# A change to a kernel

A Trainium2 kernel in raw Bass. Each change is traced through the code before it is run; then its result is given, and at the end why.

## The inputs

From the reference program:

~~~python
kernel_name = 'mk_hybrid_d2_jaxref_r8_174a96'
~~~

The reference program's inputs, by name, type and shape:

~~~text
L0_attn_a_x: float32 [2, 1024, 128]
L0_attn_a_Wq: float32 [1024, 128]
L0_attn_a_Wk: float32 [256, 128]
L0_attn_a_Wv: float32 [256, 128]
L0_attn_a_Wo: float32 [128, 1024]
L0_attn_a_qA: float32 [8, 128]
L0_attn_a_qB: float32 [1024, 8]
L0_attn_a_kA: float32 [8, 128]
L0_attn_a_kB: float32 [256, 8]
L0_attn_a_vA: float32 [8, 128]
L0_attn_a_vB: float32 [256, 8]
L0_attn_a_oA: float32 [8, 1024]
L0_attn_a_oB: float32 [128, 8]
L0_attn_b_Wq: float32 [128, 128]
L0_attn_b_bq: float32 [128]
L0_attn_b_Wk: float32 [128, 128]
L0_attn_b_bk: float32 [128]
L0_attn_b_Wv: float32 [128, 128]
L0_attn_b_bv: float32 [128]
L0_attn_b_Wo: float32 [128, 128]
L0_attn_b_bo: float32 [128]
L0_ffn_gate_query: float32 [16, 128]
L0_ffn_log_temp: float32 []
L0_ffn_w1: float32 [16, 128, 512]
L0_ffn_b1: float32 [16, 512]
L0_ffn_w2: float32 [16, 512, 128]
L0_ffn_b2: float32 [16, 128]
L1_attn_a_Wq: float32 [128, 128]
L1_attn_a_Wk: float32 [128, 128]
L1_attn_a_Wv: float32 [128, 128]
L1_attn_a_Wo: float32 [128, 128]
L1_attn_b_time_decay: float32 [128]
L1_attn_b_time_first: float32 [128]
L1_attn_b_time_mix_k: float32 [1, 1, 128]
L1_attn_b_time_mix_v: float32 [1, 1, 128]
L1_attn_b_time_mix_r: float32 [1, 1, 128]
L1_attn_b_W_key: float32 [128, 128]
L1_attn_b_W_value: float32 [128, 128]
L1_attn_b_W_receptance: float32 [128, 128]
L1_attn_b_W_output: float32 [128, 128]
L1_ffn_ln1_w: float32 [128]
L1_ffn_c_attn_w: float32 [128, 384]
L1_ffn_c_proj_w: float32 [128, 128]
L1_ffn_ln2_w: float32 [128]
L1_ffn_router_w: float32 [128, 8]
L1_ffn_w1: float32 [128, 2048]
L1_ffn_w2: float32 [2048, 128]
~~~

## The kernel

This version passes the check below. Parts that the changes do not touch are left out, as marked.

~~~python
from contextlib import ExitStack, contextmanager
import concourse.bass as bass
from concourse import mybir
import numpy as np
F32 = mybir.dt.float32
U32 = mybir.dt.uint32
BF16 = mybir.dt.bfloat16
F32R = mybir.dt.float32r
ALU = mybir.AluOpType
ACT = mybir.ActivationFunctionType
AX = mybir.AxisListType.X
P = 128
B, T = 2, 1024
NT = T // P
TT = B * NT
N = B * T
HALF = 512
MASKED = -1.0e30
NQ, NKV, HD, RANK = 16, 4, 64, 8
REP = NQ // NKV
LORA_SCALE = 16 / RANK
NH, HD8 = 16, 8
L0B_SCALE = 1.0 / np.sqrt(HD8 * 2.0) / 1.5
E0, DFF0, CAP, SINK = 16, 512, 32, 6
LN_SERIES = 0.01
E1, F1, TOPK = 8, 256, 2
# ... lines 27 to 33 stand in the diff
        if self.names[name] > 1:
            name = f"{name}_{self.names[name]}"
        return self.ctx.enter_context(self.nc.sbuf_tensor(name, shape, dt))
@contextmanager
def phase(S, n_sems):
    sems = S.pool[:n_sems]
    with S.nc.Block() as block:
        yield block, sems
    nums = [s.num for s in sems]
    S.nc.multi_engine_barrier(list(S.nc.engines), sems_to_clear=range(min(nums), max(nums) + 1))
class Chain:
    def __init__(self, eng, sem):
        self.eng, self.sem, self.n = eng, sem, 0
    def mark(self, ins):
        self.n += 1
        ins.then_inc(self.sem, 1)
        return self.n
    def wait(self):
        self.eng.wait_ge(self.sem, self.n)
    def link(self, ins):
        self.mark(ins)
        self.wait()
def load(S, pairs):
    with phase(S, 1) as (block, (landed,)):
        @block.sync
        def _(sp):
            for dst, src in pairs:
                sp.dma_start(dst, src).then_inc(landed, 16)
            sp.wait_ge(landed, 16 * len(pairs))
def layer_norm(S, src, wcol=None):
# ... lines 64 to 89 left out
        def _(act):
            act.wait_ge(var_ready, 1)
            act.activation(S.rstd[:], S.rstd[:], ACT.Sqrt).then_inc(std_ready, 1)
            for g in range(TT // 4):
                act.wait_ge(tp_ready, g + 1)
                act.activation(S.XTf[:, g * HALF:(g + 1) * HALF], S.PS[:, g % 2, :], ACT.Copy,
                               scale=1.0 if wcol is None else wcol).then_inc(tp_read, 1)
class Unit:
    def __init__(self, chains, dst, bias=None, add_scale=None, rows=P, func=None, scale=None):
        self.chains, self.dst, self.bias, self.add_scale, self.rows = chains, dst, bias, add_scale, rows
        self.func, self.scale = func, scale
def products(S, units):
    on_dve = [u.add_scale is not None or (n % 2 == 0 and u.func is None) for n, u in enumerate(units)]
    before = [sum(on_dve[:n + 1]) for n in range(len(units))]
    def used(u):
        return max(sl.stop for sl, _ in u.chains)
    with phase(S, 3) as (block, (bank_ready, dve_read, act_read)):
# ... lines 107 to 119 left out
        def _(dve):
            for n, u in enumerate(units):
# ... lines 122 to 124 left out
                bank = S.PS[0:u.rows, n % 4, 0:used(u)]
                if u.add_scale is not None:
                    dve.scalar_tensor_tensor(u.dst, bank, u.add_scale, u.dst, ALU.mult, ALU.add).then_inc(dve_read, 1)
                elif u.scale is not None:
                    dve.tensor_scalar(u.dst, bank, u.scale, None, ALU.mult).then_inc(dve_read, 1)
                elif u.bias is not None:
                    dve.tensor_scalar(u.dst, bank, u.bias, None, ALU.add).then_inc(dve_read, 1)
                else:
                    dve.tensor_copy(u.dst, bank).then_inc(dve_read, 1)
        @block.scalar
        def _(act):
            for n, u in enumerate(units):
# ... lines 137 to 139 left out
                bank = S.PS[0:u.rows, n % 4, 0:used(u)]
                act.activation(u.dst, bank, u.func or (ACT.Identity if u.bias is not None else ACT.Copy),
                               bias=u.bias if u.bias is not None else 0.0,
                               scale=u.scale if u.scale is not None else 1.0).then_inc(act_read, 1)
def channel_units(S, w, dst, src=None, bias=None, func=None, scale=None):
    src = S.XTf if src is None else src
    return [Unit([(slice(0, HALF), [(w, src[:, n * HALF:(n + 1) * HALF])])], dst[:, n * HALF:(n + 1) * HALF],
                 bias=bias, func=func, scale=scale) for n in range(N // HALF)]
def token_units(S, w, dst, src=None, bias_row=None, add_scale=None):
    src = S.XTf if src is None else src
    units = []
# ... lines 151 to 160 left out
def units_of(nk):
    out = []
    for side in range(2):
        js = range(4 * side, 4 * side + 4)
# ... lines 165 to 209 stand in the diff
                if h >= BUFS:
                    sp.wait_ge(cols_ready, (h - BUFS + 1) * nu)
                F.load(sp, h, loaded[h % BUFS])
            for h in range(min(BUFS, nh)):
                load_head(h)
            for h in range(nh):
                if lead:
                    load_c(h)
                    if BUFS <= h + 2 < nh:
                        load_head(h + 2)
                elif h + BUFS < nh:
# ... lines 221 to 272 stand in the diff
                        if tri == "window":
# ... lines 274 to 333 stand in the diff
                for what, h, i in events:
                    if what == "cols":
# ... lines 336 to 365 stand in the diff
                         skip_group_check=True)
    def cols_mm(self, pe, h, kt, out, q0, q1, stop):
        S = self.S
# ... lines 369 to 414 stand in the diff
                    act.activation(S.parts[:, n % 2, i, :], xb, ACT.Copy).then_inc(part_done, 1)
        @block.vector
        def _(dve):
            for n, (x, dst, b) in enumerate(chunks):
                xb = split_b(x)[:, b, :]
                for i in range(2):
                    dve.wait_ge(part_done, 3 * n + i + 1)
                    dve.tensor_tensor(xb, xb, S.parts[:, n % 2, i, :], ALU.subtract).then_inc(rest_done, 1)
        @block.sync
        def _(sp):
# ... lines 425 to 451 stand in the diff
        return pe.matmul(out, q, self.Kl[:, c0:c1], start=False, stop=stop, skip_group_check=True)
    def cols_mm(self, pe, h, kt, out, q0, q1, stop):
        q = self.S.Qw[:, h, q0:q1]
        pe.matmul(out, self.Kh[:, kt * P:(kt + 1) * P], q, start=True, stop=False, skip_group_check=True)
# ... lines 456 to 485 stand in the diff
        wo, oa, ob = S.sb("l0a_wo", [P, 2, P]), S.sb("l0a_oa", [RANK, 2 * P]), S.sb("l0a_ob", [RANK, P])
        OT = S.sb("l0a_ot", [P, 2, T])
        cosT, sinT = S.sb("l0a_cos", [P, T]), S.sb("l0a_sin", [P, T])
        t_cos, t_sin = S.sb("l0a_tc", [P, 2, HALF]), S.sb("l0a_ts", [P, 2, HALF])
        t_sum, t_hi = S.sb("l0a_sum", [P, 2, HALF]), S.sb("l0a_hi", [P, 2, HALF], F32R)
        load(S, [(la[:], D["l0a_la"]), (ob[:], D["l0a_ob"]), (cosT[:], D["rope_cos"]), (sinT[:], D["rope_sin"])])
        with S.nc.Fori(0, B) as b:
            with phase(S, 1) as (block, (set_up,)):
                @block.gpsimd
# ... lines 495 to 500 stand in the diff
                        (slice(0, 256), [(la[:, 1, :], lb[:, 512:768])], W[:, 512:768]),
                        (slice(0, 128), [(la[:, 2, :], lb[:, 768:896])], W[:, 768:896]),
                        (slice(0, 128), [(oa[:, 0:P], ob[:])], wo[:, 0, :]),
                        (slice(0, 128), [(oa[:, P:2 * P], ob[:])], wo[:, 1, :])]
# ... lines 505 to 510 left out
                units = []
# ... lines 512 to 518 left out
                units = []
# ... lines 520 to 525 left out
        S.ctx = outer
def rope_project(S, x, jobs, cosT, sinT, t_cos, t_sin, t_sum, t_hi):
    units = [(job, n) for job in jobs for n in range(T // HALF)]
    with phase(S, 6) as (block, (bank_ready, bank_read, summed, hi_done, lo_done, copied)):
# ... lines 530 to 538 left out
        def _(dve):
            def low(u):
                (w, ws, scale, targets), n = units[u]
                dve.wait_ge(hi_done, u + 1)
                for i, (ch, hi, lo) in enumerate(targets):
                    ins = dve.scalar_tensor_tensor(lo[:, n * HALF:(n + 1) * HALF], t_sum[ch, u % 2, :], scale,
# ... lines 545 to 574 left out
def moe_l0(S, D):
    with ExitStack() as ctx:
        outer, S.ctx = S.ctx, ctx
        tA, dA = S.sb("snk_t", [P, NT, B * E0]), S.sb("snk_d", [P, NT, B * E0])
        R = B * E0
# ... lines 580 to 582 left out
        nmB, sB, lB, vB, nvB = (S.sb(f"snk_b{x}", [R, 1]) for x in ("nm", "s", "l", "v", "nv"))
# ... lines 584 to 597 left out
        PS = S.PS
# ... lines 599 to 763 left out
                def _(dve):
                    dve.wait_ge(landed, 16 * 13)
                    dve.wait_ge(eo_ready, 4)
                    for b in range(B):
                        dve.tensor_tensor(EO[:, b, eq, :], PS[:, 2 + b, 0:P], b2[:], ALU.add).then_inc(eo_read, 1)
        units = []
# ... lines 770 to 777 left out
        S.ctx = outer
def attention_l0b(S, D):
    with ExitStack() as ctx:
        outer, S.ctx = S.ctx, ctx
        Q, K, V, OT = (S.sb(f"l0b_{x}", [P, N]) for x in "qkvo")
# ... lines 783 to 789 left out
            def _(pool):
                for i, t in enumerate((Q, K)):
                    pool.tensor_tensor(sq[:, i, :], t[:], t[:], ALU.mult).then_inc(squared, 1)
# ... lines 793 to 801 left out
            def _(act):
                for i in range(2):
                    act.wait_ge(summed, i + 1)
                    act.activation(sq[:, i, :], S.PS[:, 4 * i:4 * i + 4, :].rearrange("p a c -> p (a c)"),
                                   ACT.Sqrt).then_inc(rooted, 1)
# ... lines 807 to 817 left out
        S.ctx = outer
def attention_l1a(S, D):
    with ExitStack() as ctx:
        outer, S.ctx = S.ctx, ctx
        Q, K, V, OT = (S.sb(f"l1a_{x}", [P, N]) for x in "qkvo")
# ... lines 823 to 827 left out
        S.ctx = outer
def block_l1(S, D):
    with ExitStack() as ctx:
        outer, S.ctx = S.ctx, ctx
# ... lines 832 to 834 left out
            def _(dve):
                dve.tensor_copy(Y[:], S.XN[:]).then_inc(copied, 1)
        layer_norm(S, Y, wcol=S.ln1[:])
# ... lines 838 to 845 left out
        S.ctx = ctx
        layer_norm(S, Y, wcol=S.ln2[:])
# ... lines 848 to 850 left out
            def _(dve):
                dve.tensor_tensor(S.X[:], S.X[:], Y[:], ALU.add).then_inc(added, 1)
        S.ctx = outer
def moe_l1(S, D, Y):
    lo, ex = S.sb("rt_l", [P, TT, E1]), S.sb("rt_e", [P, TT, E1])
    mx, sm = S.sb("rt_m", [P, TT]), S.sb("rt_s", [P, TT])
# ... lines 857 to 860 left out
    PS = S.PS
# ... lines 862 to 864 left out
        def _(pe):
            for t in range(TT):
                m = pe.matmul(psr[:, t, :], S.XTf[:, t * P:(t + 1) * P], S.w["router"], start=True, stop=True)
            m.then_inc(routed, 1)
        @block.scalar
        def _(act):
            act.wait_ge(shifted, 1)
            act.activation(ex[:], lo[:], ACT.Exp).then_inc(exped, 1)
# ... lines 873 to 902 left out
            def _(sp):
                sp.dma_start(W1[:], D["l1f_w1"][ep]).then_inc(landed, 16)
                sp.dma_start(W2[:], D["l1f_w2"][ep].rearrange("(f p) c -> p f c", p=P)).then_inc(landed, 16)
                sp.wait_ge(landed, 32)
# ... lines 907 to 927 left out
            def _(act):
                for u in range(16):
                    f, n = divmod(u, 4)
                    act.wait_ge(h_ready, u + 1)
                    act.activation(H[:, f, n * HALF:(n + 1) * HALF], PS[:, u % 4, :], ACT.Gelu).then_inc(gelu_done, 1)
# ... lines 933 to 944 left out
def rwkv(S, D):
    with ExitStack() as ctx:
        outer, S.ctx = S.ctx, ctx
# ... lines 948 to 950 left out
        K, V, R = (S.sb(f"rw_{x}", [P, N]) for x in "kvr")
# ... lines 952 to 967 left out
            def _(act):
                act.activation(wdec[:], S.tdecay[:], ACT.Exp).then_inc(to_act, 1)
        for i, (name, dst) in enumerate((("k", K), ("v", V), ("r", R))):
            with phase(S, 1) as (block, (done,)):
                @block.vector
                def _(dve):
                    ch = Chain(dve, done)
                    ch.link(dve.tensor_scalar(mixb, Xs[:, :, 1:T1], S.tmix[:, i:i + 1], None, ALU.mult))
                    dve.scalar_tensor_tensor(mixb, Xs[:, :, 0:T], om[:, i:i + 1], mixb, ALU.mult, ALU.add)
            products(S, channel_units(S, S.w["rwkv"][name], dst, src=mix, func=ACT.Sigmoid if name == "r" else None))
        u = S.tfirst[:]
        with phase(S, 3) as (block, (dve_done, exp_in, exp_out)):
# ... lines 980 to 1012 left out
            def _(act):
                for b in range(B):
                    for i, x in enumerate((A, Bc, A2, B2)):
                        act.wait_ge(exp_in, 4 * b + i + 1)
                        xb = split_b(x)[:, b, :]
                        act.activation(xb, xb, ACT.Exp).then_inc(exp_out, 1)
        products(S, token_units(S, S.w["rwkv"]["o"], S.X, src=K, add_scale=1.0))
        S.ctx = outer
SQUARES = ["l0b_q", "l0b_k", "l0b_v", "l0b_o", "l1a_q", "l1a_k", "l1a_v", "l1a_o", "c_proj",
           "rw_k", "rw_v", "rw_r", "rw_o"]
def program(nc, D, out, layers=range(8)):
    with ExitStack() as ctx:
        S = Stage(nc, ctx)
        S.X, S.XN = S.sb("x_res", [P, TT, P]), S.sb("x_norm", [P, TT, P])
        S.XTf = S.sb("x_norm_t", [P, N])
        S.stats, S.mv, S.rstd = S.sb("ln_stats", [P, TT, 6]), S.sb("ln_mv", [P, TT, 2]), S.sb("ln_rstd", [P, TT])
        S.PS = ctx.enter_context(nc.psum_tensor("psum_banks", [P, 8, HALF], F32))
# ... lines 1030 to 1038 stand in the diff
               "c_attn": c_attn[:], "c_proj": squares["c_proj"][:], "router": router[:],
               "rwkv": {x: squares[f"rw_{x}"][:] for x in "kvro"}}
        S.bq, S.bk = S.sb("bq", [P, 1]), S.sb("bk", [P, 1])
# ... lines 1042 to 1059 stand in the diff
            stages[n](S, D)
        with phase(S, 1) as (block, (stored,)):
            @block.sync
            def _(sp):
                sp.dma_start(out.rearrange("(t p) c -> p t c", p=P), S.X[:]).then_inc(stored, 16)
                sp.wait_ge(stored, 16)
def layouts(i):
    f = np.float32
    D = {"x": i["L0_attn_a_x"].reshape(N, P)}
    tr = np.transpose
    half = np.concatenate([np.arange(0, HD, 2), np.arange(1, HD, 2)])
    swap = np.concatenate([half[HD // 2:], half[:HD // 2]])
    cols = []
    for g in range(NKV):
        q, k, v = [], [], []
        for pair in range(2):
# ... lines 1076 to 1083 left out
        return np.stack([np.concatenate([tr(q[c[0]]), tr(k[c[1]]), tr(v[c[2]])], axis=1) for c in cols])
# ... lines 1085 to 1093 left out
        D[n] = tr(i[src]) if src else i["L1_ffn_c_proj_w"]
# ... lines 1095 to 1103 left out
    D["l0f_b1"] = tr(i["L0_ffn_b1"].reshape(4, 4, 4, P), (0, 3, 1, 2))
    D["l0f_b2"] = i["L0_ffn_b2"].reshape(4, 4, P)
# ... lines 1106 to 1124 stand in the diff
    D["rope_cos"], D["rope_sin"] = np.concatenate([c] * 4), np.concatenate([-s, s] * 2)
    return {n: np.ascontiguousarray(a) for n, a in D.items()}
# ... lines 1127 to 1131 left out
    D = {n: nc.dram_tensor(f"in_{n}", a.shape, mybir.dt.from_np(a.dtype), kind="ExternalInput").ap()
         for n, a in arrays.items()}
# ... lines 1134 to 1137 left out
~~~

## The check

Each version is built for the chip and then run in the instruction-level simulator with its race detector on. The run must end, and the outputs must be finite and agree with the reference within bounds. A version can fail by a data race, a semaphore race, a deadlock, NaN or inf, wrong values, a read of memory that it has not written, or a refusal by the build. The simulator fills memory that was never written with NaN and refuses most reads of bytes that still belong to an earlier tile.

## Change 1, to the kernel above

~~~diff
--- before.py
+++ after.py
@@ -27,7 +27,7 @@
 class Stage:
     def __init__(self, nc, ctx):
         self.nc, self.ctx = nc, ctx
-        self.pool = [ctx.enter_context(nc.semaphore(f"stage_sem{n}")) for n in range(24)]
+        self.pool = [ctx.enter_context(nc.semaphore(f"stage_sem{n}")) for n in range(26)]
         self.names = {}
     def sb(self, name, shape, dt=F32):
         self.names[name] = self.names.get(name, 0) + 1
@@ -165,45 +165,79 @@
         for kt in range(nk(js[-1])):
             out.append((side, kt, P * next(n for n, j in enumerate(js) if nk(j) > kt)))
     return out
-def schedule(nh, nk, lead, group):
-    nu = len(units_of(nk))
-    L = max(nu, 10)
-    spots = [j * (L - 4) // 8 for j in range(NT)] + [L - 1]
-    at = [[] for _ in range((nh + lead) * L + 8)]
+def row_groups(nk):
+    if nk(NT - 1) == 1:
+        return [(0, 1, 2, 3), (4, 5, 6, 7)]
+    return [(j,) for pair in zip(range(NT - 1, 3, -1), range(4)) for j in pair]
+def schedule(nh, nk, lead, group, row_sums):
+    units, groups = units_of(nk), row_groups(nk)
+    L = max(len(units), 6)
+    behind = (2 * L + 2 if len(groups) < NT else L + L // 2 + 1) if lead else 0
+    at = [[] for _ in range(nh * L + behind + 8)]
+    if lead:
+        for h in range(nh):
+            for r in range(len(groups)):
+                spot = h * L + r * (L - 2) // len(groups)
+                at[spot].append(("rows", h, r))
+                if row_sums:
+                    at[spot + 1].append(("row_sum", h, r))
+            at[spot + (2 if row_sums else 0)].append(("parts", h, 0))
+            at[h * L + (L - 1 if len(groups) < NT else L + 2)].append(("turn", h, 0))
     for h in range(nh):
-        if lead:
-            for j, spot in enumerate(spots):
-                at[h * L + spot].append(("rows", h, j) if j < NT else ("turn", h, 0))
-    for h in range(nh):
-        g0 = (h + lead) * L
-        for u, (side, kt, c0) in enumerate(units_of(nk)):
+        g0 = h * L + behind
+        for u, (side, kt, c0) in enumerate(units):
             at[g0 + u].insert(0, ("cols", h, u))
-            at[g0 + u + 2].append(("values", h, u))
+            at[g0 + u + 1].append(("split", h, u))
+            at[g0 + u + 3].append(("values_hi", h, u))
+            at[g0 + u + 4].append(("values_lo", h, u))
             if (h + 1) % group == 0 and kt == nk(4 * side + 3) - 1:
-                at[g0 + u + 3].append(("sums", h, side))
-                at[g0 + u + 5].append(("spread", h, side))
-                at[g0 + u + 6].append(("divide", h, side))
+                if row_sums:
+                    at[g0 + u + 3].append(("spread", h, side))
+                at[g0 + u + 5].append(("divide", h, side))
     return at
 def attention(S, F, nh, nk, tri, use_max):
-    units = units_of(nk)
-    nu, lead, PS = len(units), (2 if use_max else 0), S.PS
-    at = schedule(nh, nk, lead, F.group)
-    BUFS = 4
-    with phase(S, 22) as (block, sems):
-        (v_ready, rows_ready, max_done, split_done, c_split, c_turned, c_copied, cols_ready, exp_done, pv_done,
-         inv_ready, o_copied, spread_done, divided) = sems[:14]
-        loaded, c_loaded = sems[14:18], sems[18:22]
-        def rows_bank(m, w):
-            return PS[:, 2 * (m % 2):2 * (m % 2) + 2, :].rearrange("p a c -> p (a c)")[:, 0:w]
+    units, groups = units_of(nk), row_groups(nk)
+    nu, nr, lead, PS = len(units), len(groups), use_max, S.PS
+    at = schedule(nh, nk, lead, F.group, F.row_sums)
+    BUFS, BUFP = 4, S.Pt.shape[1]
+    with phase(S, 26) as (block, sems):
+        (v_step, rows_ready, max_done, split_done, c_split, c_turned, c_copied, cols_ready, exp_done, hi_act, hi_dve,
+         lo_pool, lo_dve, pv_done, div_step, divided, row_summed, spread_done) = sems[:18]
+        loaded, c_loaded = sems[18:22], sems[22:26]
+        def dve_has(U, every):
+            return every and U % every == every - 1
+        def wait_part(eng, U, every, usual, dve):
+            n = (U + 1) // every if every else 0
+            if dve_has(U, every):
+                eng.wait_ge(dve, n)
+            else:
+                eng.wait_ge(usual, U + 1 - n)
+        def hi_made(eng, U):
+            wait_part(eng, U, F.hi_every, hi_act, hi_dve)
+        def lo_made(eng, U):
+            wait_part(eng, U, F.lo_every, lo_pool, lo_dve)
+        def lo_part(eng, U, c0, done):
+            hi_made(eng, U)
+            eng.wait_ge(exp_done, U + 1)
+            if U >= BUFP:
+                eng.wait_ge(pv_done, U - BUFP + 1)
+            b = U % BUFP
+            eng.tensor_tensor(S.Pl[:, b, c0:HALF], S.Pt[:, b, c0:HALF], S.Ph[:, b, c0:HALF].bitcast(F32),
+                              ALU.subtract).then_inc(done, 1)
+        banks = (4, 5) if lead else (0, 1, 2, 3, 4, 5)
+        turns = [e for events in at for e in events if e[0] in ("rows", "turn", "spread")]
+        turn_of = {e: m for m, e in enumerate(turns)}
+        def rows_bank(e, w):
+            m = turn_of[e] % 2
+            return PS[:, 2 * m:2 * m + 2, :].rearrange("p a c -> p (a c)")[:, 0:w]
         def c_psum(h):
-            return rows_bank(9 * h + 8, 64)[0:3 * NT, :].bitcast(BF16)
+            return rows_bank(("turn", h, 0), 64)[0:F.parts_rows, :].bitcast(BF16)
         @block.sync
         def _(sp):
             def load_c(h):
                 sp.wait_ge(c_copied, h + 1)
-                for i in range(3):
-                    sp.dma_start(F.c_rows(h)[i:i + 1, :],
-                                 S.ct[NT * i:NT * (i + 1), h % 2, :]).then_inc(c_loaded[h % BUFS], 16)
+                for i, rows in enumerate(F.c_rows(h)):
+                    sp.dma_start(rows, S.ct[24 * i:24 * (i + 1), h % 2, :]).then_inc(c_loaded[h % BUFS], 16)
             def load_head(h):
                 if not F.n_load:
                     return
@@ -221,52 +255,66 @@
                     load_head(h + BUFS)
         @block.gpsimd
         def _(pool):
-            for h in range(F.n_values):
-                if h >= 2:
-                    pool.wait_ge(pv_done, (h - 1) * nu)
-                F.prepare_v(pool, h).then_inc(v_ready, 1)
+            def values(h):
+                if h < F.n_values:
+                    if h >= F.v_bufs:
+                        pool.wait_ge(pv_done, (h - F.v_bufs + 1) * nu)
+                    F.prepare_v(pool, h, v_step)
+            values(0)
+            values(1)
+            for events in at:
+                for what, h, i in events:
+                    U = h * nu + i
+                    if what == "split" and not dve_has(U, F.lo_every):
+                        lo_part(pool, U, units[i][2], lo_pool)
+                    elif what == "values_lo" and i == nu - 1:
+                        values(h + 2)
         @block.tensor
         def _(pe):
             def head_loaded(h):
                 if F.n_load:
                     pe.wait_ge(loaded[h % BUFS], 16 * F.n_load * (h // BUFS + 1))
-            def rows_free(m):
-                if m >= 2:
-                    h, j = divmod(m - 2, 9)
-                    if j < NT:
-                        pe.wait_ge(max_done, h * NT + j + 1)
+            def rows_free(e):
+                if turn_of[e] >= 2:
+                    what, h, r = turns[turn_of[e] - 2]
+                    if what == "rows" and F.row_sums:
+                        pe.wait_ge(row_summed, h * nr + r + 1)
+                    elif what == "rows":
+                        pe.wait_ge(max_done, h * nr + r + 1)
+                    elif what == "spread":
+                        pe.wait_ge(divided, 2 * h + r + 1)
                     else:
                         pe.wait_ge(c_copied, h + 1)
             for events in at:
                 for what, h, i in events:
                     if what == "rows":
-                        m = 9 * h + i
                         if i == 0:
                             head_loaded(h)
-                        rows_free(m)
-                        w = nk(i) * P
-                        for c0 in range(0, w, HALF):
-                            c1 = min(c0 + HALF, w)
-                            hidden = tri is not None and c1 == w
-                            bank = rows_bank(m, c1)
-                            ins = F.rows_mm(pe, h, i, bank[:, c0:c1], c0, c1, not hidden)
-                            if hidden:
-                                ins = pe.matmul(bank[:, w - P:w], S.ident_b[:], S.tri_q[:], start=False, stop=True,
-                                                skip_group_check=True)
+                        rows_free((what, h, i))
+                        for n, j in enumerate(groups[i]):
+                            w = nk(j) * P
+                            for c0 in range(0, w, HALF):
+                                c1 = min(c0 + HALF, w)
+                                hidden = tri is not None and c1 == w
+                                bank = rows_bank((what, h, i), n * P + c1)[:, n * P:]
+                                ins = F.rows_mm(pe, h, j, bank[:, c0:c1], c0, c1, not hidden)
+                                if hidden:
+                                    ins = pe.matmul(bank[:, w - P:w], S.ident_b[:], S.tri_q[:], start=False, stop=True,
+                                                    skip_group_check=True)
                         ins.then_inc(rows_ready, 1)
                     elif what == "turn":
-                        rows_free(9 * h + 8)
+                        rows_free((what, h, i))
                         pe.wait_ge(c_split, h + 1)
-                        pe.transpose(c_psum(h), S.cs[:, h % 2, :, :].rearrange("p a j -> p (a j)"),
+                        pe.transpose(c_psum(h), S.cs[:, h % 2, 0:F.parts_rows // NT, :].rearrange("p a j -> p (a j)"),
                                      S.ident_b[:]).then_inc(c_turned, 1)
                     elif what == "cols":
                         side, kt, c0 = units[i]
                         U = h * nu + i
-                        if U >= 2:
-                            pe.wait_ge(exp_done, U - 1)
+                        if U >= len(banks):
+                            pe.wait_ge(exp_done, U - len(banks) + 1)
                         if i == 0:
                             if lead:
-                                pe.wait_ge(c_loaded[h % BUFS], 48 * (h // BUFS + 1))
+                                pe.wait_ge(c_loaded[h % BUFS], 16 * F.n_c * (h // BUFS + 1))
                             else:
                                 head_loaded(h)
                         hid = None
@@ -274,60 +322,80 @@
                             hid = (slice(0, HALF), S.tri_k[:])
                         elif tri == "diag" and 4 * side <= kt < 4 * side + 4:
                             hid = (slice(c0, c0 + P), S.tri_k[:, 0:P])
-                        bank = PS[:, 4 + U % 2, :]
+                        bank = PS[:, banks[U % len(banks)], :]
                         ins = F.cols_mm(pe, h, kt, bank[:, c0:HALF], side * HALF + c0, (side + 1) * HALF, hid is None)
                         if hid is not None:
                             ins = pe.matmul(bank[:, hid[0]], S.ident_b[:], hid[1], start=False, stop=True,
                                             skip_group_check=True)
                         ins.then_inc(cols_ready, 1)
-                    elif what == "values":
+                    elif what == "spread":
+                        rows_free((what, h, i))
+                        F.spread(pe, h, i, rows_bank((what, h, i), HALF)).then_inc(spread_done, 1)
+                    elif what == "values_hi":
                         side, kt, c0 = units[i]
                         U = h * nu + i
-                        pe.wait_ge(exp_done, U + 1)
+                        hi_made(pe, U)
                         if i == 0 and h < F.n_values:
-                            pe.wait_ge(v_ready, h + 1)
+                            pe.wait_ge(v_step, F.v_steps * (h + 1))
                         if h % F.group == 0 and kt == 0 and h >= F.group:
                             pe.wait_ge(divided, 2 * (h // F.group - 1) + side + 1)
-                        pe.matmul(PS[:, 6 + side, c0:HALF], F.v_tile(h, kt), S.Pt[:, U % 4, c0:HALF],
-                                  start=h % F.group == 0 and kt == 0,
-                                  stop=(h + 1) % F.group == 0 and kt == nk(4 * side + 3) - 1,
+                        pe.matmul(PS[0:F.m, 6 + side, c0:HALF], F.v_tile(h, kt), S.Ph[:, U % BUFP, c0:HALF],
+                                  start=h % F.group == 0 and kt == 0, stop=False, skip_group_check=True)
+                    elif what == "values_lo":
+                        side, kt, c0 = units[i]
+                        U = h * nu + i
+                        lo_made(pe, U)
+                        pe.matmul(PS[0:F.m, 6 + side, c0:HALF], F.v_tile(h, kt), S.Pl[:, U % BUFP, c0:HALF],
+                                  start=False, stop=(h + 1) % F.group == 0 and kt == nk(4 * side + 3) - 1,
                                   skip_group_check=True).then_inc(pv_done, 1)
-                    elif what == "spread" and F.spread:
-                        n = 2 * (h // F.group) + i
-                        pe.wait_ge(inv_ready, n + 1)
-                        pe.wait_ge(o_copied, n + 1)
-                        F.spread(pe, h, i).then_inc(spread_done, 1)
         @block.vector
         def _(dve):
             own = Chain(dve, split_done)
+            def three_parts(x, out, last):
+                own.link(dve.tensor_copy(out[:, 0, :], x))
+                own.link(dve.tensor_tensor(x, x, out[:, 0, :], ALU.subtract))
+                own.link(dve.tensor_copy(out[:, 1, :], x))
+                own.link(dve.tensor_tensor(x, x, out[:, 1, :], ALU.subtract))
+                ins = dve.tensor_copy(out[:, 2, :], x)
+                if last:
+                    ins.then_inc(c_split, 1)
             for events in at:
                 for what, h, i in events:
                     if what == "rows":
-                        dve.wait_ge(rows_ready, h * NT + i + 1)
-                        dve.tensor_reduce(S.nmax[:, h % 2, i:i + 1], rows_bank(9 * h + i, nk(i) * P), AX, ALU.max,
-                                          negate=True).then_inc(max_done, 1)
-                        if i == NT - 1:
-                            dve.wait_ge(max_done, (h + 1) * NT)
-                            nm, cs = S.nmax[:, h % 2, :], S.cs[:, h % 2]
-                            own.link(dve.tensor_copy(cs[:, 0, :], nm))
-                            own.link(dve.tensor_tensor(nm, nm, cs[:, 0, :], ALU.subtract))
-                            own.link(dve.tensor_copy(cs[:, 1, :], nm))
-                            own.link(dve.tensor_tensor(nm, nm, cs[:, 1, :], ALU.subtract))
-                            dve.tensor_copy(cs[:, 2, :], nm).then_inc(c_split, 1)
+                        js = groups[i]
+                        w = nk(js[0]) * P
+                        dve.wait_ge(rows_ready, h * nr + i + 1)
+                        dve.tensor_reduce(S.nmax[:, h % 2, js[0]:js[-1] + 1],
+                                          rows_bank((what, h, i), len(js) * w).rearrange("p (j k) -> p j k", k=w), AX,
+                                          ALU.max, negate=True).then_inc(max_done, 1)
+                    elif what == "parts":
+                        dve.wait_ge(max_done, (h + 1) * nr)
+                        three_parts(S.nmax[:, h % 2, :], S.cs[:, h % 2, 0:3], not F.row_sums)
+                        if F.row_sums:
+                            dve.wait_ge(row_summed, (h + 1) * nr)
+                            own.link(dve.reciprocal(S.rsum[:, h % 2, :], S.rsum[:, h % 2, :]))
+                            three_parts(S.rsum[:, h % 2, :], S.cs[:, h % 2, 3:6], True)
                     elif what == "turn":
                         dve.wait_ge(c_turned, h + 1)
                         if h >= 2:
-                            dve.wait_ge(c_loaded[(h - 2) % BUFS], 48 * ((h - 2) // BUFS + 1))
-                        dve.tensor_copy(S.ct[:, h % 2, :], c_psum(h)).then_inc(c_copied, 1)
-                    elif what == "sums":
+                            dve.wait_ge(c_loaded[(h - 2) % BUFS], 16 * F.n_c * ((h - 2) // BUFS + 1))
+                        dve.tensor_copy(S.ct[0:F.parts_rows, h % 2, :], c_psum(h)).then_inc(c_copied, 1)
+                    elif what == "split":
+                        U, c0 = h * nu + i, units[i][2]
+                        if dve_has(U, F.hi_every):
+                            dve.wait_ge(exp_done, U + 1)
+                            if U >= BUFP:
+                                dve.wait_ge(pv_done, U - BUFP + 1)
+                            dve.tensor_copy(S.Ph[:, U % BUFP, c0:HALF], S.Pt[:, U % BUFP, c0:HALF]).then_inc(hi_dve, 1)
+                        if dve_has(U, F.lo_every):
+                            lo_part(dve, U, c0, lo_dve)
+                    elif what == "divide":
                         dve.wait_ge(pv_done, h * nu + last_unit(units, i) + 1)
-                        F.sums(dve, h, i).then_inc(inv_ready, 1)
-                    elif what == "divide":
-                        n = 2 * (h // F.group) + i
-                        dve.wait_ge(inv_ready, n + 1)
-                        if F.spread:
-                            dve.wait_ge(spread_done, n + 1)
-                        F.divide(dve, h, i).then_inc(divided, 1)
+                        if F.row_sums:
+                            dve.wait_ge(spread_done, 2 * h + i + 1)
+                            F.divide(dve, h, i, div_step, divided, rows_bank(("spread", h, i), HALF))
+                        else:
+                            F.divide(dve, h, i, div_step, divided)
         @block.scalar
         def _(act):
             for events in at:
@@ -336,30 +404,36 @@
                         side, kt, c0 = units[i]
                         U = h * nu + i
                         act.wait_ge(cols_ready, U + 1)
-                        if U >= 4:
-                            act.wait_ge(pv_done, U - 3)
-                        act.activation(S.Pt[:, U % 4, c0:HALF], PS[:, 4 + U % 2, c0:HALF], ACT.Exp).then_inc(exp_done, 1)
-                    elif what == "sums" and F.spread:
-                        act.wait_ge(pv_done, h * nu + last_unit(units, i) + 1)
-                        n = 2 * (h // F.group) + i
-                        if n >= 2:
-                            act.wait_ge(divided, n - 1)
-                        F.copy_out(act, h, i).then_inc(o_copied, 1)
+                        if U >= BUFP:
+                            act.wait_ge(pv_done, U - BUFP + 1)
+                        b, bank = U % BUFP, PS[:, banks[U % len(banks)], c0:HALF]
+                        if not dve_has(U, F.hi_every):
+                            act.activation(S.Ph[:, b, c0:HALF], bank, ACT.Exp).then_inc(hi_act, 1)
+                        act.activation(S.Pt[:, b, c0:HALF], bank, ACT.Exp).then_inc(exp_done, 1)
+                    elif what == "row_sum":
+                        j = groups[i][0]
+                        act.wait_ge(max_done, h * nr + i + 1)
+                        if i == 0 and h >= 2:
+                            act.wait_ge(c_turned, h - 1)
+                        if h or i:
+                            act.wait_ge(row_summed, h * nr + i)
+                        act.activation(S.idle[:], rows_bank(("rows", h, i), T), ACT.Exp, bias=S.nmax[:, h % 2, j:j + 1],
+                                       accum_out=S.rsum[:, h % 2, j:j + 1]).then_inc(row_summed, 1)
 def last_unit(units, side):
     return max(u for u, x in enumerate(units) if x[0] == side)
 class NarrowHeads:
-    group, n_load, n_values = 8, 6, 16
-    def __init__(self, S, parts, b, V, OT):
-        self.S, self.parts, self.b, self.V, self.OT = S, parts, b, V, OT
+    group, n_load, n_values, v_bufs, v_steps, m = 4, 4, 16, 4, 1, 96
+    row_sums, parts_rows, n_c = False, 3 * NT, 1
+    def __init__(self, S, parts, b, OT, use_max):
+        self.hi_every, self.lo_every = (0, 3) if use_max else (2, 2)
+        self.S, self.parts, self.b, self.OT = S, parts, b, OT
     def load(self, sp, h, sem):
         qp, kp = self.parts
-        own = slice(HD8 * h, HD8 * (h + 1))
         for i in range(3):
-            rows = slice(24 * i, 24 * (i + 1))
-            q = qp[own, i, self.b, :].unsqueeze(0).to_broadcast([3, HD8, T])
-            k = kp[own, :, self.b, :].rearrange("r j t -> j r t")
-            sp.dma_start(self.S.Qst[rows, h % 4, :], q).then_inc(sem, 16)
-            sp.dma_start(self.S.Kst[rows, h % 4, :], k).then_inc(sem, 16)
+            sp.dma_start(self.S.Qst[24 * i:24 * (i + 1), h % 4, :],
+                         qp[h, i, :, self.b, :].unsqueeze(0).to_broadcast([3, HD8, T])).then_inc(sem, 16)
+        sp.dma_start(self.S.Kst[0:72, h % 4, :],
+                     kp[h, :, :, self.b, :].rearrange("j r t -> (j r) t").unsqueeze(0).to_broadcast([3, 24, T])).then_inc(sem, 16)
     def rows_mm(self, pe, h, j, out, c0, c1, stop):
         S = self.S
         return pe.matmul(out, S.Qst[0:96, h % 4, j * P:(j + 1) * P], S.Kst[0:96, h % 4, c0:c1], start=True, stop=stop,
@@ -369,46 +443,51 @@
         return pe.matmul(out, S.Kst[:, h % 4, kt * P:(kt + 1) * P], S.Qst[:, h % 4, q0:q1], start=True, stop=stop,
                          skip_group_check=True)
     def c_rows(self, h):
-        return self.S.Qst[96:99, h % 4, :]
-    def prepare_v(self, pool, h):
-        S = self.S
-        v0, s0 = (0, 64) if h < 8 else (64, 0)
-        mask = S.rowmask[:, h, :, :]
-        pool.tensor_tensor(S.Vm[:, h % 2, :, v0:v0 + 64], self.V[:, self.b, :, v0:v0 + 64],
-                           mask[:, :, v0:v0 + 64].to_broadcast([P, NT, 64]), ALU.mult)
-        return pool.tensor_copy(S.Vm[:, h % 2, :, s0:s0 + 64], mask[:, :, s0:s0 + 64].to_broadcast([P, NT, 64]))
+        return [self.S.Qst[96:99, h % 4, :]]
+    def prepare_v(self, pool, h, step):
+        S, c = self.S, HD8 * (h % 4)
+        to = S.Vm[:, h % 4, :, 0:64].rearrange("p t (i c) -> p t i c", i=2)[:, :, :, c:c + HD8]
+        pool.tensor_copy(to, S.Vs[:, self.b, :, :, HD8 * h:HD8 * (h + 1)]).then_inc(step, 1)
     def v_tile(self, h, kt):
-        return self.S.Vm[:, h % 2, kt, :]
-    def halves(self, h):
-        return (slice(0, 64), slice(64, 72)) if h < 8 else (slice(64, 128), slice(0, 8))
-    def sums(self, dve, h, side):
-        ch, sm = self.halves(h)
-        return dve.reciprocal(self.S.Rs[sm, side, :], self.S.PS[sm, 6 + side, :])
-    def copy_out(self, act, h, side):
-        ch, sm = self.halves(h)
-        return act.activation(self.S.Ou[ch, side, :], self.S.PS[ch, 6 + side, :], ACT.Copy)
-    def spread(self, pe, h, side):
-        ch, sm = self.halves(h)
-        return pe.matmul(self.S.PS[ch, 6 + side, :], self.S.sel[sm, ch], self.S.Rs[sm, side, :], start=True, stop=True)
-    def divide(self, dve, h, side):
-        ch, sm = self.halves(h)
-        return dve.tensor_tensor(self.OT[ch, self.b, side * HALF:(side + 1) * HALF], self.S.Ou[ch, side, :],
-                                 self.S.PS[ch, 6 + side, :], ALU.mult)
-def split_heads(S, jobs):
+        return self.S.Vm[:, h % 4, kt, :]
+    def divide(self, dve, h, side, step, divided):
+        S, g = self.S, h // 4
+        n, cols, ch = 2 * g + side, slice(side * HALF, (side + 1) * HALF), slice(32 * g, 32 * (g + 1))
+        bank = S.PS[:, 6 + side, :]
+        dve.tensor_copy(S.Ou[ch, side, :], bank[32:64, :]).then_inc(step, 1)
+        dve.tensor_copy(S.Rs[ch, side, :], bank[64:96, :]).then_inc(step, 1)
+        done = 2 * n + (n == NH // 2 - 1)
+        dve.wait_ge(step, done + 1)
+        dve.tensor_tensor(S.Ou[ch, side, :], bank[0:32, :], S.Ou[ch, side, :], ALU.add).then_inc(divided, 1)
+        if h == NH - 1:
+            dve.wait_ge(step, done + 2)
+            dve.reciprocal(S.Rs[:, side, :], S.Rs[:, side, :]).then_inc(step, 1)
+            dve.wait_ge(step, done + 3)
+            dve.wait_ge(divided, n + 1)
+            dve.tensor_tensor(self.OT[:, self.b, cols], S.Ou[:, side, :], S.Rs[:, side, :], ALU.mult)
+def split_heads(S, jobs, V):
     chunks = [(x, dst, b) for x, dst in jobs for b in range(B)]
-    with phase(S, 4) as (block, (part_done, rest_done, stored, ones_set)):
+    with phase(S, 5) as (block, (part_done, rest_done, stored, ones_set, v_hi)):
         @block.gpsimd
         def _(pool):
             for i, t in enumerate((S.Qst, S.Kst)):
                 pool.memset(t[64:128, :, :], 0.0).then_inc(ones_set, 1)
             pool.wait_ge(ones_set, 2)
             pool.memset(S.Kst[96:99, :, :], 1.0).then_inc(ones_set, 1)
+            pool.wait_ge(ones_set, 3)
+            for b in range(B):
+                hi, lo = S.Vs[:, b, :, 0, :], S.Vs[:, b, :, 1, :]
+                pool.tensor_copy(hi, V[:, b]).then_inc(v_hi, 1)
+                pool.wait_ge(v_hi, b + 1)
+                pool.tensor_tensor(lo, V[:, b], hi.bitcast(F32), ALU.subtract)
+            for h in range(4):
+                pool.tensor_copy(S.Vm[:, h, :, :], S.rowmask[:, h:h + 1, :].to_broadcast([P, NT, 96])).then_inc(ones_set, 1)
         @block.scalar
         def _(act):
             for n, (x, dst, b) in enumerate(chunks):
                 xb = split_b(x)[:, b, :]
                 if n >= 2:
-                    act.wait_ge(stored, 16 * (n - 1))
+                    act.wait_ge(stored, 48 * (n - 1))
                 for i in range(3):
                     if i:
                         act.wait_ge(rest_done, 2 * n + i)
@@ -425,27 +504,33 @@
             for n, (x, dst, b) in enumerate(chunks):
                 sp.wait_ge(part_done, 3 * n + 3)
                 if n >= 1:
-                    sp.wait_ge(stored, 16 * n)
-                sp.dma_start(dst[:, :, b, :], S.parts[:, n % 2, :, :]).then_inc(stored, 16)
-            sp.wait_ge(stored, 16 * len(chunks))
+                    sp.wait_ge(stored, 48 * n)
+                for i in range(3):
+                    sp.dma_start(dst[:, i, :, b, :], S.parts[:, n % 2, i, :]).then_inc(stored, 16)
+            sp.wait_ge(stored, 48 * len(chunks))
 def narrow_attention(S, Q, K, V, OT, nk, tri, use_max):
     with ExitStack() as ctx:
         outer, S.ctx = S.ctx, ctx
         S.Qst, S.Kst = S.sb("q_stack", [P, 4, T], BF16), S.sb("k_stack", [P, 4, T], BF16)
         S.parts = S.sb("parts", [P, 2, 3, T], BF16)
-        S.Vm = S.sb("v_masked", [P, 2, NT, P])
+        S.Vm = S.sb("v_masked", [P, 4, NT, 96], F32R)
         S.Rs, S.Ou = S.sb("sum_inv", [P, 2, HALF]), S.sb("o_sum", [P, 2, HALF])
-        split_heads(S, [(Q, S.q_parts), (K, S.k_parts)])
+        S.Pt, S.Ph, S.Pl = (S.sb(n, [P, 8, HALF], dt) for n, dt in (("probs", F32), ("probs_hi", F32R), ("probs_lo", F32R)))
+        S.Vs = S.sb("v_split", [P, B, NT, 2, P], F32R)
+        V = V.rearrange("p (b t c) -> p b t c", b=B, c=P)
+        split_heads(S, [(Q, S.q_parts), (K, S.k_parts)], V)
         with S.nc.Fori(0, B) as b:
-            F = NarrowHeads(S, (S.q_parts, S.k_parts), b, V.rearrange("p (b t c) -> p b t c", b=B, c=P), split_b(OT))
+            F = NarrowHeads(S, (S.q_parts, S.k_parts), b, split_b(OT), use_max)
             attention(S, F, NH, nk, tri, use_max)
         S.ctx = outer
 def split_b(t):
     return t.rearrange("p (b t) -> p b t", b=B)
 class WideHeads:
-    group, n_load, n_values, spread = 1, 0, 2, None
-    def __init__(self, S, Kh, Kl, Vs, OT):
-        self.S, self.Kh, self.Kl, self.Vs, self.OT = S, Kh, Kl, Vs, OT
+    group, n_load, n_values, v_bufs, v_steps, m = 1, 0, 1, 1, 2, P
+    row_sums, parts_rows, n_c = True, 6 * NT, 2
+    hi_every, lo_every = 3, 3
+    def __init__(self, S, Kh, Kl, V, OT):
+        self.S, self.Kh, self.Kl, self.V, self.OT = S, Kh, Kl, V, OT
     def rows_mm(self, pe, h, j, out, c0, c1, stop):
         q = self.S.Qw[:, h, j * P:(j + 1) * P]
         pe.matmul(out, q, self.Kh[:, c0:c1], start=True, stop=False, skip_group_check=True)
@@ -456,30 +541,34 @@
         pe.matmul(out, self.Kl[:, kt * P:(kt + 1) * P], q, start=False, stop=False, skip_group_check=True)
         return pe.matmul(out, self.S.ones_b[:], self.S.crow[:, h, q0:q1], start=False, stop=stop, skip_group_check=True)
     def c_rows(self, h):
-        return self.S.crow[0:3, h, :]
-    def prepare_v(self, pool, h):
-        o = h % 2
-        pool.memset(self.S.Vm[:, o, :, HD * (1 - o):HD * (2 - o)], 1.0)
-        return pool.tensor_copy(self.S.Vm[:, o, :, HD * o:HD * (o + 1)], self.Vs[:, :, HD * o:HD * (o + 1)])
+        return [self.S.crow[0:3, h, :], self.S.irow[0:3, h, :]]
+    def prepare_v(self, pool, h, step):
+        hi, lo = self.S.Vm[:, :, 0:HD], self.S.Vm[:, :, HD:P]
+        pool.tensor_copy(hi, self.V[:, :, 0:HD]).then_inc(step, 1)
+        pool.wait_ge(step, 1)
+        pool.tensor_tensor(lo, self.V[:, :, 0:HD], hi.bitcast(F32), ALU.subtract).then_inc(step, 1)
     def v_tile(self, h, kt):
-        return self.S.Vm[:, h % 2, kt, :]
-    def halves(self, h):
-        a, b = slice(0, HD), slice(HD, P)
-        return (a, b) if h % 2 == 0 else (b, a)
-    def sums(self, dve, h, side):
-        ch, sm = self.halves(h)
-        return dve.reciprocal(self.S.Rs[ch, side, :], self.S.PS[sm, 6 + side, :])
-    def divide(self, dve, h, side):
-        ch, sm = self.halves(h)
-        return dve.tensor_tensor(self.OT[ch, h // 2, side * HALF:(side + 1) * HALF], self.S.PS[ch, 6 + side, :],
-                                 self.S.Rs[ch, side, :], ALU.mult)
+        return self.S.Vm[:, kt, :]
+    def spread(self, pe, h, side, out):
+        return pe.matmul(out, self.S.ones_b[:], self.S.irow[:, h, side * HALF:(side + 1) * HALF], start=True, stop=True)
+    def divide(self, dve, h, side, step, divided, inv):
+        S, n, ch = self.S, 2 * h + side, slice(HD * (h % 2), HD * (h % 2 + 1))
+        bank, o = S.PS[:, 6 + side, :], S.Ou[ch, side, :]
+        dve.tensor_copy(o, bank[HD:P, :]).then_inc(step, 1)
+        dve.wait_ge(step, 2 * n + 1)
+        dve.tensor_tensor(o, bank[0:HD, :], o, ALU.add).then_inc(step, 1)
+        dve.wait_ge(step, 2 * n + 2)
+        dve.tensor_tensor(self.OT[ch, h // 2, side * HALF:(side + 1) * HALF], o, inv[ch, :], ALU.mult).then_inc(divided, 1)
 def attention_l0a(S, D):
     with ExitStack() as ctx:
         outer, S.ctx = S.ctx, ctx
         V = S.sb("l0a_v", [P, NT, P])
         Kh, Kl = S.sb("l0a_kh", [P, T], F32R), S.sb("l0a_kl", [P, T], F32R)
         S.Qw, S.crow = S.sb("l0a_qw", [P, REP, T], F32R), S.sb("l0a_crow", [P, REP, T], BF16)
-        S.Vm, S.Rs = S.sb("l0a_vm", [P, 2, NT, P]), S.sb("l0a_rs", [P, 2, HALF])
+        S.irow = S.sb("l0a_irow", [P, REP, T], BF16)
+        S.Vm, S.Ou = S.sb("l0a_vm", [P, NT, P], F32R), S.sb("l0a_ou", [P, 2, HALF])
+        S.Pt, S.Ph, S.Pl = (S.sb("l0a_" + n, [P, 6, HALF], dt) for n, dt in (("p", F32), ("ph", F32R), ("pl", F32R)))
+        S.idle = S.sb("l0a_idle", [P, T], BF16)
         Xb = S.sb("l0a_xb", [P, T])
         W = S.sb("l0a_w", [P, 896])
         lb, la = S.sb("l0a_lb", [RANK, 896]), S.sb("l0a_la", [RANK, 3, P])
@@ -495,6 +584,7 @@
                 def _(pool):
                     pool.tensor_copy(Xb[:], split_b(S.XTf)[:, b, :])
                     pool.memset(S.crow[:], 0.0)
+                    pool.memset(S.irow[:], 0.0)
             with S.nc.Fori(0, NKV) as g:
                 load(S, [(W[:], D["l0a_w"][g]), (lb[:], D["l0a_lb"][g]), (wo[:], D["l0a_wo"][g]), (oa[:], D["l0a_oa"][g])])
                 lora = [(slice(0, HALF), [(la[:, 0, :], lb[:, 0:512])], W[:, 0:512]),
@@ -1030,9 +1120,10 @@
         S.ident, S.group = (S.sb(x, [P, P]) for x in ("ident", "group_ones"))
         S.ones = S.sb("ones", [P, P])
         S.iota, S.tokid = S.sb("iota", [P, T]), S.sb("token_id", [P, NT])
-        S.rowmask, S.sel = S.sb("rowmask", [P, NH, 1, P]), S.sb("sel", [P, P])
+        S.rowmask = S.sb("rowmask", [P, 4, 96])
         S.ident_b, S.ones_b, S.tri_q = (S.sb(x, [P, P], BF16) for x in ("ident_b", "ones_b", "tri_q"))
         S.tri_k = S.sb("tri_k", [P, HALF], BF16)
+        hidden_q, hidden_k = S.sb("hidden_q", [P, P]), S.sb("hidden_k", [P, P])
         squares = {n: S.sb(f"w_{n}", [P, P]) for n in SQUARES}
         c_attn, router, S.gq = S.sb("w_c_attn", [P, 3 * P]), S.sb("w_router", [P, E1]), S.sb("w_gq", [P, E0])
         S.w = {"L0_attn_b": {x: squares[f"l0b_{x}"][:] for x in "qkvo"}, "L1_attn_a": {x: squares[f"l1a_{x}"][:] for x in "qkvo"},
@@ -1042,18 +1133,24 @@
         S.bv, S.bo = S.sb("bv", [1, P]), S.sb("bo", [1, P])
         S.ltemp, S.ln1, S.ln2 = S.sb("ltemp", [P, 1]), S.sb("ln1", [P, 1]), S.sb("ln2", [P, 1])
         S.tmix, S.tdecay, S.tfirst = S.sb("tmix", [P, 3]), S.sb("tdecay", [P, 1]), S.sb("tfirst", [P, 1])
-        S.nmax, S.cs, S.ct = S.sb("neg_max", [P, 2, NT]), S.sb("c_split", [P, 2, 3, NT], BF16), S.sb("c_turned", [3 * NT, 2, P], BF16)
-        S.Pt = S.sb("probs", [P, 4, HALF])
-        S.q_parts, S.k_parts = (nc.dram_tensor(n, (P, 3, B, T), BF16).ap() for n in ("q_parts", "k_parts"))
+        S.nmax, S.cs, S.ct = S.sb("neg_max", [P, 2, NT]), S.sb("c_split", [P, 2, 6, NT], BF16), S.sb("c_turned", [6 * NT, 2, P], BF16)
+        S.rsum = S.sb("row_sums", [P, 2, NT])
+        S.q_parts, S.k_parts = (nc.dram_tensor(n, (NH, 3, HD8, B, T), BF16).ap() for n in ("q_parts", "k_parts"))
         small = [(squares[n][:], D[n]) for n in SQUARES]
-        small += [(S.X[:], D["x"].rearrange("(t p) c -> p t c", p=P)), (S.ident[:], D["ident"]), (S.sel[:], D["sel"]), (S.ident_b[:], D["ident_b"]), (S.ones_b[:], D["ones_b"]),
-                  (S.tri_q[:], D["tri_q"]), (S.tri_k[:], D["tri_k"]),
+        small += [(S.X[:], D["x"].rearrange("(t p) c -> p t c", p=P)), (S.ident[:], D["ident"]), (hidden_q[:], D["hidden"]), (hidden_k[:], D["hidden_t"]),
                   (S.group[:], D["group"]), (S.ones[:], D["ones"]), (S.iota[:], D["iota"]), (S.tokid[:], D["tokid"]),
-                  (S.rowmask[:, :, 0, :], D["rowmask"].to_broadcast([P, NH, P])),
+                  (S.rowmask[:], D["rowmask"].to_broadcast([P, 4, 96])),
                   (c_attn[:], D["c_attn"]), (router[:], D["router"]), (S.gq[:], D["gq"]), (S.bq[:], D["bq"]), (S.bk[:], D["bk"]),
                   (S.bv[:], D["bv"]), (S.bo[:], D["bo"]), (S.ltemp[:], D["ltemp"].to_broadcast([P, 1])), (S.ln1[:], D["ln1"]),
                   (S.ln2[:], D["ln2"]), (S.tmix[:], D["tmix"]), (S.tdecay[:], D["tdecay"]), (S.tfirst[:], D["tfirst"])]
         load(S, small)
+        with phase(S, 1) as (block, (narrowed,)):
+            @block.vector
+            def _(dve):
+                dve.memset(S.ones_b[:], 1.0)
+                dve.tensor_copy(S.ident_b[:], S.ident[:])
+                dve.tensor_copy(S.tri_q[:], hidden_q[:])
+                dve.tensor_copy(S.tri_k.rearrange("p (r q) -> p r q", q=P), hidden_k[:].unsqueeze(1).to_broadcast([P, 4, P]))
         stages = [attention_l0a, moe_l0, attention_l0b, moe_l0, attention_l1a, block_l1, rwkv, block_l1]
         for n in layers:
             layer_norm(S, S.X)
@@ -1106,19 +1203,12 @@
     D["l1f_w1"] = tr(i["L1_ffn_w1"].reshape(P, 4, 2 * F1), (1, 0, 2))
     D["l1f_w2"] = i["L1_ffn_w2"].reshape(4, 2 * F1, P)
     D["ident"], D["ones"] = np.eye(P, dtype=f), np.ones((P, P), f)
-    import ml_dtypes
-    bf = ml_dtypes.bfloat16
     hidden = np.where(np.arange(P)[None, :] > np.arange(P)[:, None], f(MASKED), f(0))
-    D["tri_q"], D["tri_k"] = hidden.astype(bf), np.tile(tr(hidden), (1, 4)).astype(bf)
-    D["ident_b"], D["ones_b"] = np.eye(P).astype(bf), np.ones((P, P)).astype(bf)
+    D["hidden"], D["hidden_t"] = hidden, np.ascontiguousarray(tr(hidden))
     D["group"] = np.kron(np.eye(NH, dtype=f), np.ones((HD8, HD8), f))
     D["iota"] = np.tile(np.arange(T, dtype=f), (P, 1))
     D["tokid"] = (np.arange(P)[:, None] + P * np.arange(NT)[None, :]).astype(f)
-    own = (np.arange(P)[None, :] // HD8 == np.arange(NH)[:, None])
-    place = (64 + np.arange(NH)) % 64 % 8 + np.where(np.arange(NH) < 8, 64, 0)
-    at_sum = np.arange(P)[None, :] == place[:, None]
-    D["rowmask"] = (own | at_sum).astype(f)[None]
-    D["sel"] = (tr(at_sum).astype(f) @ own.astype(f)).astype(f)
+    D["rowmask"] = np.concatenate([np.zeros((4, 64), f), np.kron(np.eye(4, dtype=f), np.ones((1, HD8), f))], 1)[None]
     inv = (f(1) / np.power(f(10000.0), np.arange(0, HD, 2, dtype=f) / f(HD))).astype(f)
     ang = np.arange(T, dtype=f)[:, None] * inv[None, :]
     c, s = tr(np.cos(ang)), tr(np.sin(ang))
~~~

### Trace

1. The hunks in order.
 - `Stage.pool`: 24 to 26 semaphores.
 - `row_groups` and `schedule`: new events "parts", "row_sum", "split", "values_hi" and "values_lo"; `behind` replaces the shift by two heads.
 - `attention`: 18 named semaphores plus two sets of four. Row banks 0-3 are dealt by `turn_of`; column banks are 4,5, or 0-5 without lead; values use 6,7. Probabilities are kept in `Pt`, `Ph`, `Pl`. ACT gains a row sum into `S.rsum`.
 - `NarrowHeads`: `Vm` of 96 columns, four slots; parts in DRAM as (NH, 3, HD8, B, T).
 - `split_heads`: fills `Vs` and `Vm`; three stores per chunk.
 - `WideHeads`: hi/lo V, `irow`, `spread`, a new `divide`.
 - `program` and `layouts`: constants made on chip; `sel` removed; `rowmask` reshaped.

2. Semaphores. `phase(S, 26)` takes `sems[:18]`, then `sems[18:22]` and `sems[22:26]`: 18+4+4 = 26, equal to the pool. The core has 256, of which some are reserved. The left-hand tuple counts 11 names on its first line and 7 on its second, 18 in all. Closed.

3. `split_heads` stores. Each chunk makes three DMAs of 16 on `stored`, 48 in all. SP issues chunk n after `sp.wait_ge(stored, 48 * n)`. ACT for chunk 2 waits 48, which is the whole of chunk 0, the earlier user of slot 0; chunk 1 cannot add to that count before SP itself passes 48. For n = 3 the wait is 96. The threshold is always a full count. Closed.

4. Narrow loads. Qst receives 3 DMAs and Kst receives one for rows 0:72, matching `n_load` 4. Block i of Qst holds part i three times, and each Kst block holds parts 0-2, giving nine products. `memset(t[64:128])` and the ones in rows 96:99 finish in an earlier phase.

5. Narrow values. For h = 5, c = 8*(5%4) = 8 and slot 1: the same columns as h = 1, so the zeros and ones laid by `S.rowmask[:, h:h+1, :]` stay. Pool waits `pv_done` for (5-4+1)*nu = 2nu, all of heads 0 and 1. `rowmask` columns 64:96 hold the eight ones per head, so `bank[64:96]` holds sums. PE waits `v_step` for h+1. Closed.

6. Narrow `divide` counts. For n = 0: two copies raise `step` to 2, the add waits 1. For n = 6 (h = 15, side 0): base 12, copies make 13 and 14, the reciprocal waits 14 and makes 15, the product waits 15. For n = 7: `done` = 14+1 = 15; copies make 16 and 17, the reciprocal makes 18, the wait is 18. All match. Each tensor op has at most one PSUM input, as the Trainium skill's PSUM page demands; the final product reads `Ou` and `Rs` both from partition 0.

7. Wide `divide`: two increments per n, waits 2n+1 and 2n+2. `o` and `bank[0:HD]` are one SBUF and one PSUM input; `inv[ch]` is the only PSUM input of the product. Legal.

8. Wide schedule, assuming the causal shape: units are 4 + 8 = 12, L = 12, `groups` has eight single rows, `behind` = 12+6+1 = 19. The rows of head 0 stand at 0,1,2,3,5,6,7,8, each `row_sum` one later, "parts" at 8+2 = 10, "turn" at 14. The first columns stand at 19. `c_psum(0)` holds 48 rows from `cs[:, 0, 0:6]`, and `ct` has 48 partitions. A full deadlock search needs the caller's `nk`, which is left out, but "rows" always precede their "parts" and "turn" in list order.

9. Row banks. Rows r and r+2 share a pair of banks. `rows_free` for rows (0,7) looks at turn 5 and waits `row_summed` for 0*8+5+1 = 6. So the ACT read of row 5 is over before PE overwrites. DVE's max and ACT's exponential on one bank are ordered by `act.wait_ge(max_done, h * nr + i + 1)`. No bank conflict between the two readers.

10. New reader of `nmax`. ACT runs `act.activation(S.idle[:], rows_bank(...), ACT.Exp, bias=S.nmax[:, h % 2, j:j + 1], accum_out=...)`. Row 6 waits `max_done` 7 and `row_summed` 6; row 7 waits `max_done` 8 and `row_summed` 7. Who else touches `nmax`? DVE, in "rows", where it writes the maxima, and in "parts". Its code is:
 `dve.wait_ge(max_done, (h + 1) * nr)`
 `three_parts(S.nmax[:, h % 2, :], S.cs[:, h % 2, 0:3], not F.row_sums)`
 and only afterwards `dve.wait_ge(row_summed, (h + 1) * nr)`.
 Inside `three_parts`, `x` is `nmax` itself, and `own.link(dve.tensor_tensor(x, x, out[:, 0, :], ALU.subtract))` writes the remainder back over all eight columns.

11. Does anything order that subtract after ACT's bias reads? DVE's last outside wait before it is `rows_ready` 8 for the max of row 7. PE issued row 7 after `row_summed` 6 (step 9), so rows 0 to 5 are covered and rows 6 and 7 are not. `max_done` 8 is DVE's own increment. `own.link` waits on `split_done`, also DVE's own. Between the max at spot 8 and "parts" at 10 there is no other DVE event for head 0, as columns start at 19. So ACT's reads of `nmax[:, 0, 6]` and `nmax[:, 0, 7]` and DVE's write of `nmax[:, 0, 0:8]` are unordered. The engines have separate streams joined only by semaphores, as the Trainium skill's big-picture page says.

12. Size of the overlap: ACT starts row 7 only after row 6's exponential over 1024 columns, while DVE needs just one small copy before the subtract. The biases of rows 6 and 7 may then read the remainder instead of the maximum. That gives wrong sums, or overflow, besides the race. The wait on `row_summed` that follows protects `rsum` alone.

13. Is this path taken? `WideHeads.row_sums` is True, and "parts" exists only with lead, that is `use_max`. The caller for layer 0 is left out. Without lead, `turn_of` would still deal "spread", but `crow` and `irow` would stay zero from the memset and the output would be zero; so the class needs lead. Layer 0 attention is also the first stage run. The narrow heads with lead have no `row_sum`, so their in-place split meets no ACT reader.

14. Remaining places. `S.rsum` is rewritten for head h+2 after `act.wait_ge(c_turned, h - 1)`, which follows the last split. `irow` is memset for rows 3 to 127, and rows 0:3 are loaded with `n_c` = 2 DMAs of 16. `ident_b`, `ones_b`, `tri_q` and `tri_k` are written before the stages. Whether the builder takes `ct[24 * i:24 * (i + 1)]` of shape [24,128] into [3,1024] is not shown by the printed lines; one-row and three-block copies of the like kind stood before.

15. Weighing: the certain fault is step 11, an unordered write and read of `nmax` at the first head of the first attention, present on every schedule. A refusal by the build over a DMA shape is only possible. Wrong values would follow from the same race, but the detector meets the race first. The forecast is a data race.

Verdict before the run: it fails with a data race (chance of passing: 6 in 100).

### Result

The version failed with a data race.

~~~text
RaceCondition: Single-core race (core 0)
WRITE(neg_max) without proper synchronization with prior op READ(neg_max) which is Activation instruction #29, but this WRITE is only synchronized with Activation instructions through #28.
Prior Instruction I-1919 : ACT Activation wait:S[stage_sem16]>=6 out=[dt.bfloat16@l0a_idle_set:[[1024, 128], [1, 1024]], dt.float32@row_sums_set+4:[[16, 128], [1, 1]]] in=[dt.float32@psum_banks_set:[[4096, 128], [1, 1024]], dt.float32@neg_max_set+4:[[16, 128], [1, 1]], 1, 0] func=ActivationFunctionType.Exp  update:S[stage_sem16]++1
Current Instruction I-1556 : DVE TensorTensor wait:S[stage_sem3]>=1 out=[dt.float32@neg_max_set:[[16, 128], [1, 8]]] in=[dt.float32@neg_max_set:[[16, 128], [1, 8]], dt.bfloat16@c_split_set:[[96, 128], [1, 8]]] op=AluOpType.subtract  update:S[stage_sem3]++1
~~~

## Trying a fix

Step 11 found it. `stage_sem16` is `row_summed`; its wait for 6 marks group 6, whose bias is column 4 (`neg_max_set+4`). The DVE subtract, waiting on `stage_sem3` (`split_done`), is ordered only through #28, not #29. The existing `row_summed` wait must precede the first `three_parts`.

~~~diff
--- before.py
+++ after.py
@@ -371,7 +371,8 @@
                     elif what == "parts":
                         dve.wait_ge(max_done, (h + 1) * nr)
+                        if F.row_sums:
+                            dve.wait_ge(row_summed, (h + 1) * nr)
                         three_parts(S.nmax[:, h % 2, :], S.cs[:, h % 2, 0:3], not F.row_sums)
                         if F.row_sums:
-                            dve.wait_ge(row_summed, (h + 1) * nr)
                             own.link(dve.reciprocal(S.rsum[:, h % 2, :], S.rsum[:, h % 2, :]))
                             three_parts(S.rsum[:, h % 2, :], S.cs[:, h % 2, 3:6], True)
~~~

The count (h + 1) * nr covers all eight bias reads of head h before `nmax` is overwritten. No other engine waits for the first `three_parts` of this event, so moving the same wait within one event adds no cycle. No semaphore or space total changes. The remaining risk is a hidden second fault: the row sum reads all T columns, and the PSUM turns around "spread" are safe only for some shapes; full-width rows are likely in layer 0. Chance of passing: 87 in 100.

The patched version passed the check.

The run confirms the cause and the patch; the patched version was not run on a chip. The patch cures the fault with the wait that already stood in the event. The forecast's full-width rows rest on the left-out `nk`, as its "likely" says.

## Why change 1 failed

The rule that decides the case is in the message and in the Trainium skill's architecture page: engines run in parallel and are joined only by semaphores. The in-place split also stood in the kernel before the change, where no ACT instruction read `nmax`, so DVE's own maxima were all it had to wait for. A chip could read a remainder as the bias, so it could be harmed; not run.

The trace in hindsight. The forecast was right, by the real cause; steps 10 and 11 decided it.

Step 11 is false in "ACT's reads of `nmax[:, 0, 6]` and `nmax[:, 0, 7]`". Those are group indices; the order of `row_groups` is 7, 0, 6, 1, 5, 2, 4, 3, so the columns are 4 and 3.

Step 8 rests on a left-out `nk`. The exponential reads `T` columns for every row, so likely `nk` is 8 throughout: 16 units and "parts" at 14, not 10. Step 11 repeats the spots 8, 10 and 19, which would then be 12, 14 and 25. The race does not depend on it.

Step 9's "Rows r and r+2 share a pair of banks" holds for head 0 alone: from head 1 on, "turn" and "spread" events are dealt among the rows. The waits it counts for head 0 are right.

Step 14 is false in two places. The memset covers all 128 rows of `irow`, and of the two DMAs counted by `n_c` one loads `crow` and one loads `irow`. The quoted wait on `c_turned` is head h's own and covers head h-2; for head h+2 the count is h+1.

The pass of the patched version settles for the build and simulator the DMA shapes doubted in step 14. Step 13 inferred the lead path from left-out lines; the message's row-sum activation confirms it.

To carry over. When an engine gains a read of a buffer that another engine later writes, check that the first such write is ordered after the reader's completion, by the writer's own wait or through waits of other engines; a wait placed after that write does not cover it.
